# A change to a kernel

A Trainium2 kernel in raw Bass. Each change is traced through the code before it is run; then its result is given, and at the end why.

## The inputs

The reference program's inputs, by name, type and shape:

~~~text
x: float32 [3125, 128]
src: int32 [103125]
dst: int32 [103125]
edge_attr_32: float32 [103125, 32]
edge_attr_64: float32 [103125, 64]
edge_weight: float32 [103125]
L0_gnn_weight: float32 [128, 128]
L0_gnn_bias: float32 [128]
L1_gnn_rad_w0: float32 [64, 256]
L1_gnn_rad_b0: float32 [256]
L1_gnn_rad_w1: float32 [256, 128]
L1_gnn_rad_b1: float32 [128]
L1_gnn_sph_w0: float32 [32, 256]
L1_gnn_sph_b0: float32 [256]
L1_gnn_sph_w1: float32 [256, 128]
L1_gnn_sph_b1: float32 [128]
L1_gnn_wq: float32 [128, 128]
L1_gnn_wk: float32 [128, 128]
L1_gnn_wv: float32 [128, 128]
~~~

## The kernel

This version passes the check below. Parts that the changes do not touch are left out, as marked.

~~~python
from contextlib import ExitStack
import concourse.bass as bass
from concourse import mybir
P = 128
WIN = 64
TILES = 4
GE = P * TILES
HEADS, HD = 8, 16
RAD, SPH, HID = 64, 32, 256
EPS = 1e-5
AVG_NEIGHBORS = 16.0
UNROLL = 4
FIRST, LAST = 3, 2
CHUNK = 4
F32 = mybir.dt.float32
F32R = mybir.dt.float32r
BF16 = mybir.dt.bfloat16
I32 = mybir.dt.int32
ALU = mybir.AluOpType
ACT = mybir.ActivationFunctionType
AX = mybir.AxisListType
class Step:
    def __init__(self, c, unroll=1, i=0, p=0, total=0):
        self.c, self.unroll, self.i, self.p, self.total = c, unroll, i, p, total
    @property
    def n(self):
        return self.i * self.unroll + self.c
    @property
    def tick(self):
        return self.p * self.total + self.n
    def before(self, k):
        return isinstance(self.n, int) and self.n < k
    def is_last(self, k=1):
        return isinstance(self.n, int) and self.n >= self.total - k
    def slot(self, k):
        return self.c % k
    def round(self, k):
        per_pass = (self.total - self.slot(k) + k - 1) // k
        return self.p * per_pass + self.i * (self.unroll // k) + self.c // k
    def __add__(self, d):
        return Step(self.c + d, self.unroll, self.i, self.p, self.total)
    def __sub__(self, d):
        return self + (-d)
class MlpSemaphores:
    def __init__(self, sem, sems, w):
        self.s_x = sems(f"s_x_{w}_", 2)
        self.s_hi = sem(f"s_hi_{w}")
        self.s_lo = sem(f"s_lo_{w}")
        self.s_l1 = sem(f"s_l1_{w}")
        self.s_silu = sem(f"s_silu_{w}")
        self.s_w = sem(f"s_w_{w}")
def run_steps(eng, total, step, p=0):
    turns = (total - FIRST - LAST) // UNROLL
    assert FIRST + turns * UNROLL + LAST == total and turns > 0
    for c in range(FIRST):
        step(Step(c, p=p, total=total))
    with eng.Fori(0, turns) as i:
        for j in range(UNROLL):
            step(Step(FIRST + j, UNROLL, i, p, total))
    for c in range(total - LAST, total):
        step(Step(c, p=p, total=total))
def at(eng, value):
    return value if isinstance(value, int) else eng.snap(value)
def ds(start, size):
    return bass.DynSlice(start, size)
def build(nc, x, x_pad, src_idx, src_e, dst_e, dst_row, dst_first, cut_e, rad_t, sph_t, w_l0, b_l0, rad_w0, rad_b0,
          rad_w1, rad_b1, sph_w0, sph_b0, sph_w1, sph_b1, wq, wk, wv, out):
    N, D = x.shape
    NB = x_pad.shape[1]
    NP = NB * P
    G = dst_row.shape[0]
    COLS = G * TILES
    WINDOWS = NP // WIN
    PAIRS = G // 2
    DEG_COLS = 18
    DEG_STEPS = -(-COLS // DEG_COLS)
    DEG_STEPS += (FIRST + LAST - DEG_STEPS) % UNROLL
    CHUNKS = -(-NB // CHUNK)
    XS_DVE = 0, NB * 3 // 10, NB * 6 // 10
    XS_ACT = NB * 6 // 10, NB * 8 // 10, NB
    HI = NP // WIN
    with ExitStack() as ctx:
        def sb(name, shape, dt=F32):
            return ctx.enter_context(nc.sbuf_tensor(name, shape, dt))
        def sem(name):
            return ctx.enter_context(nc.semaphore(name))
        def sems(name, k):
            return [sem(f"{name}{i}") for i in range(k)]
        first_d = nc.dram_tensor("first_d", (1, PAIRS), F32).ap()
        relrow_d = nc.dram_tensor("relrow_d", (G, GE), BF16).ap()
        xs_d = nc.dram_tensor("xs_d", (NP, D), F32).ap()
        kv_d = nc.dram_tensor("kv_d", (NP, 2 * D), F32).ap()
        w_d = nc.dram_tensor("w_d", (PAIRS * P, TILES * D), F32).ap()
        q_d = nc.dram_tensor("q_d", (3, NP + WIN, D), BF16).ap()
        acc = sb("acc", [P, NP + WIN])
        nodes = sb("nodes", [P, NB, D])
        gath = sb("gath", [P, 4, TILES * 2 * D])
        idx = sb("idx", [P, 4, 2 * TILES], I32)
        onehot = sb("onehot", [P, 2, 2 * TILES, WIN])
        onehot_t = sb("onehot_t", [P, 2, GE], BF16)
        relrow_sb = sb("relrow_sb", [P, 4, GE], BF16)
        qwin = sb("qwin", [P, 2, 2, D], BF16)
        xraw = sb("xraw", [RAD, 2, 2, GE])
        xsplit = sb("xsplit", [P, 2, 2, GE], F32R)
        hid = sb("hid", [P, 2, 4, GE])
        prod = sb("prod", [P, 2, TILES * D])
        w_sb = sb("w_sb", [P, 2, TILES * D])
        msg = sb("msg", [P, 2, TILES, D])
# ... lines 109 to 112 left out
        cut = sb("cut", [P, COLS])
        relrow0 = sb("relrow0", [PAIRS, 2, GE])
        relrow = sb("relrow", [PAIRS, 2, GE], BF16)
        base_f = sb("base_f", [P, PAIRS])
        base_i = sb("base_i", [1, PAIRS], I32)
        off = sb("off", [P, 1])
        passes_i = sb("passes_i", [1, 1], I32)
        iota_win = sb("iota_win", [P, WIN])
        iota_part = sb("iota_part", [P, 1])
        ident = sb("ident", [P, P])
        ones = sb("ones", [P, P])
        ones_bf = sb("ones_bf", [3, P], BF16)
        small = sb("small", [P, 16])
        dinv = sb("dinv", [P, NB])
        deg = sb("deg", [P, NB])
        w_l0_sb = sb("w_l0_sb", [P, D])
        b_l0_sb = sb("b_l0_sb", [P, D])
# ... lines 130 to 142 left out
        q_rest = sb("q_rest", [P, CHUNK * D])
        meanvar = sb("meanvar", [P, NB, 2])
        rstd = sb("rstd", [P, NB])
        src_i = sb("src_i", [P, COLS], I32)
        dig_i = sb("dig_i", [P, 2, COLS], I32)
        dig = sb("dig", [P, 2, DEG_STEPS * DEG_COLS], BF16)
        iota_dig = sb("iota_dig", [P, WIN, DEG_COLS], BF16)
        iota_tmp = sb("iota_tmp", [P, WIN, DEG_COLS])
        lo_hot = sb("lo_hot", [P, 4, WIN, DEG_COLS], BF16)
        hi_hot = sb("hi_hot", [P, 4, HI, DEG_COLS], BF16)
        dst_ei = sb("dst_ei", [P, COLS], I32)
        dst_rowi = sb("dst_rowi", [PAIRS, 2, GE], I32)
        dst_f = sb("dst_f", [P, COLS])
        xs_sb = gath[:, :, :].rearrange("p a b -> p (a b)")[:, 0:NB * D].rearrange("p (b f) -> p b f", b=NB)
        x_raw = hid[:, :, :, :].rearrange("p a b c -> p (a b c)")[:, 0:NB * D].rearrange("p (b f) -> p b f", b=NB)
        kv_out = gath[:, :, :].rearrange("p c (b f) -> p c b f", b=CHUNK)
        def blocks(c):
            return range(CHUNK * c, min(NB, CHUNK * (c + 1)))
        bank = [ctx.enter_context(nc.psum_tensor(f"bank{i}", [P, 512], F32)) for i in range(8)]
        hid_ps = bank[0:4]
        w_ps = bank[4]
        q_ps = bank[5:7]
        sum_ps = bank[7]
        sum1_ps = bank[5:7]
        s_dst = sem("s_dst")
        s_src = sem("s_src")
        s_wts = sem("s_wts")
        s_const = sem("s_const")
        s_first = sem("s_first")
        s_firstb = sem("s_firstb")
        s_pre = sem("s_pre")
        s_set = sem("s_set")
        s_viol = sem("s_viol")
        s_hot = sem("s_hot")
        s_degmm = sem("s_degmm")
# ... lines 178 to 215 left out
        s_qw = sems("s_qw", 2)
# ... lines 217 to 239 left out
        WEIGHTS = 16 * 19
        def chunks_in(slot, k):
            return len(range(slot, CHUNKS, k))
        block = ctx.enter_context(nc.Block())
        def passes(eng):
            return eng.value_load(passes_i[0:1, 0:1], min_val=1, max_val=WINDOWS)
        @block.sync
        def _(sp):
            sp.dma_start(src_i[:, :], src_e).then_inc(s_src, 16)
            sp.dma_start(base_i[:, :], dst_first).then_inc(s_dst, 16)
            sp.dma_start(dst_ei[:, :], dst_e).then_inc(s_dst, 16)
# ... lines 251 to 259 left out
            for j in range(4):
                sp.dma_start(w0_raw[j * SPH:(j + 1) * SPH, 1, :], sph_w0).then_inc(s_wts, 16)
            for j, b in enumerate((rad_b0, sph_b0)):
                sp.dma_start(b0[:, 2 * j:2 * j + 2], b.rearrange("(c p) -> p c", p=P),
                             allow_slow_non_contiguous=True).then_inc(s_wts, 16)
            for j, w in enumerate((rad_w1, sph_w1)):
                sp.dma_start(w1[:, 2 * j:2 * j + 2, :], w.rearrange("(c p) f -> p c f", p=P)).then_inc(s_wts, 16)
            for j, b in enumerate((rad_b1, sph_b1)):
                sp.dma_start(b1_row[0:1, j, :], b.rearrange("(o f) -> o f", o=1)).then_inc(s_wts, 16)
            sp.wait_ge(s_set, SET.first)
            sp.dma_start(first_d, base_f[0:1, :]).then_inc(s_first, 16)
            sp.wait_ge(s_first, 16)
            sp.dma_start(base_f[:, :], first_d[0, :].partition_broadcast(P)).then_inc(s_firstb, 16)
            sp.wait_ge(s_set, SET.b1)
            sp.dma_start(b1_bf[:, :], b1_parts[0:1, :, :]).then_inc(s_b1, 16)
            xs_rows = xs_d.rearrange("(b p) f -> p b f", p=P)
# ... lines 276 to 284 left out
            def load_features(s, mlp, odd):
                edge = at(sp, (s.n * 2 + odd) * GE)
                if not s.before(2):
                    sp.wait_ge(mlp.s_lo, (s - 2).tick + 1)
                sp.dma_start(xraw[:, s.slot(2), 0, :], rad_t[:, ds(edge, GE)]).then_inc(mlp.s_x[s.slot(2)], 16)
                for j in range(2):
                    sp.dma_start(xraw[j * SPH:(j + 1) * SPH, s.slot(2), 1, :],
                                 sph_t[:, ds(edge, GE)]).then_inc(mlp.s_x[s.slot(2)], 16)
            def load_idx(s, s_idx, s_gath):
                first = at(sp, s.n * 2)
                if not s.before(4):
                    for j in range(2):
                        sp.wait_ge(s_gath[2 * s.slot(2) + j], ((s - 4).round(2) + 1) * 16 * TILES)
                sp.dma_start(idx[:, s.slot(4), :].rearrange("p (j t) -> p j t", j=2),
                             src_idx[:, ds(first, 2), :]).then_inc(s_idx[s.slot(4)], 16)
            def store_weights(s):
                row = at(sp, s.n * P)
                sp.wait_ge(s_wcopy, s.tick + 1)
                sp.dma_start(w_d[ds(row, P), :],
                             w_sb[:, s.slot(2), :]).then_inc(s_wstore[s.slot(2)], 16)
            def sweep1(s):
                load_idx(s, s_idx1, s_gath1)
                load_features(s, mlp1, 0)
                if not s.before(3):
                    store_weights(s - 3)
                if s.is_last():
                    store_weights(s - 2)
                    store_weights(s - 1)
                    store_weights(s)
# ... lines 314 to 320 left out
            for c in range(CHUNKS):
                n, rows = len(blocks(c)), slice(blocks(c)[0] * P, (blocks(c)[-1] + 1) * P)
                sp.wait_ge(s_projc, blocks(c)[-1] // 2 + 1)
                sp.dma_start(kv_d[rows, :].rearrange("(b p) f -> p b f", p=P),
                             kv_out[:, c % 4, 0:n, :]).then_inc(s_kvt[c % 4], 16)
                sp.wait_ge(s_lo, c + 1)
                for part in range(3):
                    sp.dma_start(q_d[part, rows, :].rearrange("(b p) f -> p b f", p=P),
                                 q_parts[:, c % 4, part, 0:n * D].rearrange("p (b f) -> p b f", f=D)
                                 ).then_inc(s_qt[c % 4], 16)
                    if c == 1:
                        sp.dma_start(q_d[part, NP:NP + WIN, :],
                                     q_parts[0:WIN, 1, part, 0:D]).then_inc(s_qt[1], 16)
            def sweep2(s):
                a, h = s.slot(2), slice(2 * s.slot(2), 2 * s.slot(2) + 2)
                load_idx(s, s_idx2, s_gath2)
                if s.before(1):
                    load_features(s, mlp2, 1)
                    load_features(s + 1, mlp2, 1)
                elif not s.before(2):
                    load_features(s, mlp2, 1)
                if s.before(1):
                    sp.wait_ge(s_pass2, s.p * 4 + 2)
                    sp.dma_start(relrow_d.rearrange("(p j) e -> p j e", j=2), relrow[:, :, :]).then_inc(s_relrow, 16)
                    sp.wait_ge(s_relrow, s.p * 16 + 16)
                row, first = at(sp, s.n * P), at(sp, s.n * 2)
                if not s.before(2):
                    sp.wait_ge(s_hott, (s - 2).tick * 2 + 2)
                sp.dma_start(relrow_sb[:, h, :],
                             relrow_d[ds(first, 2), :].partition_broadcast(P)).then_inc(s_rr[a], 16)
                base = sp.value_load(base_i[0:1, ds(s.n, 1)], min_val=0, max_val=NP - 1)
                if not s.before(2):
                    sp.wait_ge(s_q, (s - 2).tick * 2 + 2)
                if s.before(1):
                    for j in range(4):
                        sp.wait_ge(s_qt[j], 48 * (chunks_in(j, 4) + (j == 1)))
                for part, to in enumerate((qwin[0:WIN, a, 0, :], qwin[WIN:2 * WIN, a, 0, :], qwin[0:WIN, a, 1, :])):
                    sp.dma_start(to, q_d[part, ds(base, WIN), :]).then_inc(s_qw[a], 16)
                if not s.before(2):
                    sp.wait_ge(s_qkw, (s - 2).tick * 2 + 1)
                sp.dma_start(w_sb[:, a, :],
                             w_d[ds(row, P), :]).then_inc(s_wload[a], 16)
            with sp.Fori(0, n_pass) as p:
                run_steps(sp, PAIRS, sweep2, p)
# ... lines 365 to 371 left out
                                 nodes[:, full[0]:full[-1] + 1, :]).then_inc(s_out, 16)
            if N % P:
                sp.dma_start(out[N // P * P:N, :], nodes[0:N % P, N // P, :]).then_inc(s_out, 16)
            sp.wait_ge(s_out, 16 * (-(-(N // P) // CHUNK) + (1 if N % P else 0)))
        @block.gpsimd
        def _(pool):
            pool.iota(iota_tmp[:, :, :], [[1, WIN], [0, DEG_COLS]], base=0, channel_multiplier=0,
                      allow_small_or_imprecise_dtypes=True).then_inc(s_const, 1)
            pool.memset(dig[:, :, COLS:DEG_STEPS * DEG_COLS], 255.0).then_inc(s_const, 1)
            pool.iota(iota_win[:, :], [[1, WIN]], base=0, channel_multiplier=0,
                      allow_small_or_imprecise_dtypes=True).then_inc(s_const, 1)
            pool.wait_ge(s_const, 3)
            for j in range(P // WIN):
                pool.iota(iota_part[j * WIN:(j + 1) * WIN, :], [[0, 1]], base=0, channel_multiplier=1,
                          allow_small_or_imprecise_dtypes=True).then_inc(s_const, 1)
            pool.wait_ge(s_const, 5)
            pool.memset(ones[:, :], 1.0).then_inc(s_const, 1)
            pool.memset(ones_bf[:, :], 1.0).then_inc(s_const, 1)
            pool.memset(ident[:, :], 0.0).then_inc(s_const, 1)
            pool.wait_ge(s_const, 8)
            pool.affine_select(out=ident[:, :], in_=ident[:, :], compare_op=ALU.not_equal, fill=1.0, base=0,
                               pattern=[[-1, P]], channel_multiplier=1).then_inc(s_const, 1)
            pool.memset(acc[:, :], 0.0).then_inc(s_const, 1)
            done = [0]
            def step(ins):
                done[0] += 1
                ins.then_inc(s_set, 1)
                return done[0]
            def step_wait(v):
                pool.wait_ge(s_set, v)
# ... lines 402 to 441 left out
            def gather(s, s_idx, s_gath, used, table, width):
                pool.wait_ge(s_idx[s.slot(4)], s.round(4) * 16 + 16)
                for j in range(2):
                    k = 2 * s.slot(2) + j
                    if not s.before(2):
                        pool.wait_ge(*used(s - 2, j))
                    pool.sem_inc(s_go, 1)
                    for t in range(TILES):
                        pool.indirect_dma_start(gath[:, k, t * width:(t + 1) * width], None, table,
                                                bass.IndirectOffsetOnAxis(ap=idx[:, s.slot(4), j * TILES + t:j * TILES + t + 1], axis=0)
                                                ).then_inc(s_gath[k], 16)
            def used1(s, j):
                return s_sum1, s.tick + 1
            def used2(s, j):
                return s_msg, s.tick * 2 + j + 1
# ... lines 457 to 467 left out
        def _(act):
            act.wait_ge(s_pre, PRE.deg)
            act.activation(dinv[:, :], dinv[:, :], ACT.Sqrt).then_inc(s_degp, 1)
            act.wait_ge(s_wts, WEIGHTS)
# ... lines 472 to 478 left out
            def split_hi(s, mlp):
                act.wait_ge(mlp.s_x[s.slot(2)], (s.round(2) + 1) * 48)
                if not s.before(2):
                    act.wait_ge(mlp.s_l1, ((s - 2).tick + 1) * 4)
                act.activation(xsplit[0:RAD, s.slot(2), :, :], xraw[:, s.slot(2), :, :], ACT.Copy).then_inc(mlp.s_hi, 1)
            def silu(s, mlp):
                for c in range(4):
                    act.wait_ge(mlp.s_l1, s.tick * 4 + c + 1)
                    if c == 0 and not s.before(2):
                        act.wait_ge(mlp.s_w, (s - 2).tick + 1)
                    act.activation(hid[:, s.slot(2), c, :], hid_ps[c][:, :], ACT.Silu,
                                   bias=b0[:, c:c + 1]).then_inc(mlp.s_silu, 1)
            def activate(s, mlp):
                if s.before(1):
                    split_hi(s, mlp)
                    split_hi(s + 1, mlp)
                    silu(s, mlp)
                if not s.is_last(2):
                    split_hi(s + 2, mlp)
                if not s.is_last():
                    silu(s + 1, mlp)
            def sweep1(s):
                activate(s, mlp1)
                act.wait_ge(mlp1.s_w, s.tick + 1)
                if not s.before(2):
                    act.wait_ge(s_wstore[s.slot(2)], ((s - 2).round(2) + 1) * 16)
                act.activation(w_sb[:, s.slot(2), :], w_ps[:, :], ACT.Copy).then_inc(s_wcopy, 1)
            with act.Fori(0, n_pass) as p:
# ... lines 507 to 510 left out
            def root(c, s_var, s_std):
                act.wait_ge(s_var, c + 1)
                r = rstd[:, blocks(c)[0]:blocks(c)[-1] + 1]
                act.activation(r, r, ACT.Sqrt).then_inc(s_std, 1)
            def scaled(c, s_shift, s_norm):
                act.wait_ge(s_shift, c + 1)
                for b in blocks(c):
                    act.activation(nodes[:, b, :], nodes[:, b, :], ACT.Identity, bias=shift[:, b:b + 1],
                                   scale=rstd[:, b:b + 1]).then_inc(s_norm, 1)
            def copy_transposes(c):
                act.wait_ge(s_tr, c + 1)
                if c >= 2:
                    act.wait_ge(s_proj, blocks(c - 2)[-1] + 1)
                cols = slice(0, len(blocks(c)) * P)
                act.activation(x_t[:, c % 2, cols], bank[2 + c % 2][:, cols], ACT.Copy).then_inc(s_trc, 1)
            def q_hi(c):
                cols = slice(0, len(blocks(c)) * D)
                act.wait_ge(s_projq, c + 1)
                if c >= 4:
                    act.wait_ge(s_qt[c % 4], 48 * (c // 4) + (48 if c % 4 == 1 else 0))
                act.activation(q_parts[:, c % 4, 0, cols], bank[4 + c % 2][:, cols], ACT.Copy).then_inc(s_hi, 1)
            def q_mid(c):
                cols = slice(0, len(blocks(c)) * D)
                act.wait_ge(s_rest, c + 1)
                act.activation(q_parts[:, c % 4, 1, cols], q_rest[:, cols], ACT.Copy).then_inc(s_mid, 1)
            def copy_kv(c):
                if c >= 4:
                    act.wait_ge(s_kvt[c % 4], c // 4 * 16)
                for b in blocks(c)[::2]:
                    n = min(2, NB - b)
                    act.wait_ge(s_proj, b + n)
                    act.activation(kv_out[:, c % 4, b % CHUNK:b % CHUNK + n, :].rearrange("p b f -> p (b f)"),
                                   bank[6 + b // 2 % 2][:, 0:n * 2 * D], ACT.Copy).then_inc(s_projc, 1)
            root(0, s_var, s_std)
            root(1, s_var, s_std)
# ... lines 546 to 568 left out
        def _(pe):
            def count(s):
                b = s.slot(4)
                pe.wait_ge(s_hot, s.n + 1)
                for t in range(DEG_COLS):
                    one = isinstance(s.n, int)
                    mm = pe.matmul(bank[1][0:WIN, 0:HI], lo_hot[:, b, :, t], hi_hot[:, b, :, t],
                                   start=(one and s.n == 0 and t == 0),
                                   stop=(one and s.n == DEG_STEPS - 1 and t == DEG_COLS - 1),
                                   skip_group_check=True)
                mm.then_inc(s_degmm, 1)
            run_steps(pe, DEG_STEPS, count)
            pe.wait_ge(s_const, 9)
            pe.wait_ge(s_pre, PRE.viol)
            pe.matmul(bank[0][:, 0:1], ones[:, :], small[:, 2:3], start=True, stop=True).then_inc(s_viol, 1)
            pe.wait_ge(s_pre, PRE.passes)
            n_pass = passes(pe)
            pe.wait_ge(s_wts, WEIGHTS)
            pe.wait_ge(s_set, SET.all)
            pe.wait_ge(s_b1, 16)
            def layer1(s, mlp):
                b = s.slot(2)
                pe.wait_ge(mlp.s_lo, s.tick + 1)
                for c in range(4):
                    if not s.before(1):
                        pe.wait_ge(mlp.s_silu, (s - 1).tick * 4 + c + 1)
                    m, cols = c // 2, slice((c % 2) * P, (c % 2) * P + P)
                    mm = pe.matmul(hid_ps[c][:, :], w0_hi[:, m, cols], xsplit[:, b, m, :], start=True, stop=(m == 1))
                    if m == 0:
                        mm = pe.matmul(hid_ps[c][:, :], w0_lo[:, m, cols], xsplit[:, b, m, :], start=False, stop=True)
                    mm.then_inc(mlp.s_l1, 1)
            def layer2(s, mlp, s_read, per_step):
                b = s.slot(2)
                if not s.before(1):
                    pe.wait_ge(s_read, s.tick * per_step)
                pe.matmul(w_ps[:, :], ones_bf[:, :], b1_bf[:, :], start=True, stop=False, skip_group_check=True)
                for c in range(4):
                    pe.wait_ge(mlp.s_silu, s.tick * 4 + c + 1)
                    for t in range(TILES):
                        mm = pe.matmul(w_ps[:, t * D:(t + 1) * D], hid[:, b, c, t * P:(t + 1) * P], w1[:, c, :],
                                       start=False, stop=(c == 3), skip_group_check=True)
                mm.then_inc(mlp.s_w, 1)
            def sum1(s):
                b = s.slot(2)
# ... lines 613 to 615 left out
                for j in range(2):
                    k = 2 * b + j
                    pe.wait_ge(s_gath1[k], (s.round(2) + 1) * 16 * TILES)
                    for t in range(TILES):
                        mm = pe.matmul(sum1_ps[b][:, 0:WIN], gath[:, k, t * D:(t + 1) * D],
                                       onehot[:, b, j * TILES + t, :], start=(j == 0 and t == 0),
                                       stop=(j == 1 and t == TILES - 1))
                mm.then_inc(s_sum1, 1)
            def sweep1(s):
                if s.before(1):
                    layer1(s, mlp1)
                if not s.is_last():
                    layer1(s + 1, mlp1)
                layer2(s, mlp1, s_wcopy, 1)
                sum1(s)
# ... lines 631 to 634 left out
            def convolve(c):
                if c >= 2:
                    pe.wait_ge(s_row, blocks(c - 2)[-1] + 1)
                for b in blocks(c):
                    at = b % CHUNK * D
                    mm = pe.matmul(bank[c % 2][:, at:at + D], acc[:, b * P:(b + 1) * P], w_l0_sb[:, :],
                                   start=True, stop=True, skip_group_check=True)
                mm.then_inc(s_conv, 1)
            def transpose(c):
                if c >= 2:
                    pe.wait_ge(s_trc, c - 1)
                for b in blocks(c):
                    pe.wait_ge(s_norm, b + 1)
                    at = b % CHUNK * P
                    mm = pe.transpose(bank[2 + c % 2][:, at:at + P], nodes[:, b, :], ident[:, :])
                mm.then_inc(s_tr, 1)
            def project(c):
                pe.wait_ge(s_trc, c + 1)
                if c >= 2:
                    pe.wait_ge(s_rest, c - 1)
                for b in blocks(c):
                    at = b % CHUNK * P
                    mm = pe.matmul(bank[4 + c % 2][:, at:at + D], x_t[:, c % 2, at:at + P], wqkv[:, 0:D],
                                   start=True, stop=True, skip_group_check=True)
                mm.then_inc(s_projq, 1)
                for b in blocks(c):
                    if b >= 4 and b % 2 == 0:
                        pe.wait_ge(s_projc, b // 2 - 1)
                    at, to = b % CHUNK * P, b % 2 * 2 * D
                    pe.matmul(bank[6 + b // 2 % 2][:, to:to + 2 * D], x_t[:, c % 2, at:at + P], wqkv[:, D:3 * D],
                              start=True, stop=True, skip_group_check=True).then_inc(s_proj, 1)
            convolve(0)
            convolve(1)
# ... lines 668 to 672 left out
                    project(c - 1)
            project(CHUNKS - 1)
            pe.wait_ge(s_projc, (NB + 1) // 2)
            def expand_q(s, j):
                pe.wait_ge(s_hott, s.tick * 2 + j + 1)
                if j == 0:
                    pe.wait_ge(s_qw[s.slot(2)], (s.round(2) + 1) * 48)
                if not s.before(1):
                    pe.wait_ge(s_qk, (s - 1).tick * 2 + j + 1)
                for t in range(TILES):
                    to, edges = q_ps[j][:, t * D:(t + 1) * D], slice(t * P, (t + 1) * P)
                    pe.matmul(to, onehot_t[:, j, edges], qwin[:, s.slot(2), 0, :], start=True, stop=False,
                              skip_group_check=True)
                    mm = pe.matmul(to, onehot_t[0:WIN, j, edges], qwin[0:WIN, s.slot(2), 1, :], start=False, stop=True,
                                   skip_group_check=True)
                mm.then_inc(s_q, 1)
            def sum2(s, j):
                pe.wait_ge(s_msg, s.tick * 2 + j + 1)
                if j == 0 and not s.before(1):
                    pe.wait_ge(s_acc2, s.tick)
                for t in range(TILES):
                    mm = pe.matmul(sum_ps[:, 0:WIN], msg[:, j, t, :], onehot[:, s.slot(2), j * TILES + t, :],
                                   start=(j == 0 and t == 0), stop=(j == 1 and t == TILES - 1),
                                   skip_group_check=True)
                mm.then_inc(s_sum2, 1)
            def sweep2(s):
                if s.before(1):
                    layer1(s, mlp2)
                    expand_q(s, 0)
                    expand_q(s, 1)
                if not s.is_last():
                    layer1(s + 1, mlp2)
                if not s.before(1):
                    sum2(s - 1, 1)
                layer2(s, mlp2, s_qkw, 2)
                if not s.is_last():
                    expand_q(s + 1, 0)
                sum2(s, 0)
                if not s.is_last():
                    expand_q(s + 1, 1)
                else:
                    sum2(s, 1)
# ... lines 715 to 717 left out
            for c in range(CHUNKS):
                if c >= 2:
                    pe.wait_ge(s_frow, c - 1)
                for b in blocks(c):
                    at = b % CHUNK * P
                    mm = pe.transpose(bank[c % 2][:, at:at + P], acc[:, b * P:(b + 1) * P], ident[:, :])
                mm.then_inc(s_ftr, 1)
        @block.vector
        def _(dve):
            done = [0]
            def pre(ins):
                done[0] += 1
                ins.then_inc(s_pre, 1)
                return done[0]
            def pre_wait(v):
                dve.wait_ge(s_pre, v)
            def pair_bcast(row):
                return row.unsqueeze(2).to_broadcast([P, PAIRS, 2 * TILES])
            def by_pair(t):
                return t.rearrange("p (g t) -> p g t", t=2 * TILES)
            dve.wait_ge(s_const, 2)
            pre(dve.tensor_copy(iota_dig[:, :, :], iota_tmp[:, :, :]))
            dve.wait_ge(s_src, 16)
            pre(dve.tensor_scalar(dig_i[:, 0, :], src_i[:, :], WIN - 1, None, ALU.bitwise_and))
            v = pre(dve.tensor_scalar(dig_i[:, 1, :], src_i[:, :], WIN.bit_length() - 1, None, ALU.logical_shift_right))
            pre_wait(v)
            v = pre(dve.tensor_copy(dig[:, :, 0:COLS], dig_i[:, :, :]))
            pre_wait(v)
            def hots(s):
                b = s.slot(4)
                if not s.before(4):
                    dve.wait_ge(s_degmm, (s - 4).n + 1)
                for j, (hot, w) in enumerate(((lo_hot, WIN), (hi_hot, HI))):
                    digits = dig[:, j, ds(s.n * DEG_COLS, DEG_COLS)].unsqueeze(1).to_broadcast([P, w, DEG_COLS])
                    last = dve.tensor_tensor(hot[:, b, :, :], digits, iota_dig[:, 0:w, :], ALU.is_equal)
                last.then_inc(s_hot, 1)
            run_steps(dve, DEG_STEPS, hots)
            dve.wait_ge(s_set, SET.rel)
            pre(dve.tensor_reduce(small[:, 0:1], rel[:, :], AX.X, ALU.max))
            pre(dve.tensor_reduce(small[:, 1:2], rel[:, :], AX.X, ALU.min))
            dve.wait_ge(s_degmm, DEG_STEPS)
            by_half = bank[1][0:WIN, 0:HI].rearrange("p (b h) -> p h b", h=2)
            pre(dve.tensor_copy(deg[0:WIN, :], by_half[:, 0, :]))
            v = pre(dve.tensor_copy(deg[WIN:P, :], by_half[:, 1, :]))
            pre_wait(v)
            v = pre(dve.tensor_scalar(dinv[:, :], deg[:, :], 1.0, None, ALU.max))
            assert v == PRE.deg, v
            dve.wait_ge(s_degp, 1)
            v = pre(dve.reciprocal(dinv[:, :], dinv[:, :]))
            pre_wait(v)
            v = pre(dve.scalar_tensor_tensor(out=dinv[:, :], in0=deg[:, :], scalar=0.5, in1=dinv[:, :],
                                             op0=ALU.is_gt, op1=ALU.mult))
            assert v == PRE.dinv, v
            dve.wait_ge(s_wts, WEIGHTS)
# ... lines 772 to 788 left out
            assert v == PRE.passes, v
            v = pre(dve.tensor_scalar(base_f[:, :], base_f[:, :], small[:, 3:4], None, ALU.mult))
            v_rb = pre(dve.tensor_scalar(small[0:PAIRS, 4:5], relrow0[:, 0, 0:1], small[0:PAIRS, 3:4], None, ALU.mult))
            pre_wait(v)
            pre(dve.tensor_tensor(by_pair(rel0[:, :]), by_pair(dst_f[:, :]), pair_bcast(base_f[:, :]), ALU.subtract))
            pre_wait(v_rb)
            pre(dve.tensor_scalar(relrow0[:, :, :], relrow0[:, :, :], small[0:PAIRS, 4:5], None, ALU.subtract))
            dve.wait_ge(s_const, 10)
            dve.wait_ge(s_set, SET.all)
            v = pre(dve.memset(off[:, :], 0.0))
            pre_wait(v)
            n_pass = passes(dve)
            def start_pass(p, s_pass, rows):
                steps = 4 if rows else 3
                if rows:
                    dve.tensor_scalar(relrow[:, :, :], relrow0[:, :, :], off[0:PAIRS, 0:1], None,
                                      ALU.subtract).then_inc(s_pass, 1)
                dve.tensor_scalar(base_i[:, :], base_f[0:1, :], off[0:1, 0:1], None, ALU.add).then_inc(s_pass, 1)
                dve.tensor_scalar(rel[:, :], rel0[:, :], off[:, 0:1], None, ALU.subtract).then_inc(s_pass, 1)
                dve.wait_ge(s_pass, p * steps + steps - 1)
                dve.tensor_scalar(off[:, :], off[:, :], float(WIN), None, ALU.add).then_inc(s_pass, 1)
                dve.wait_ge(s_pass, p * steps + steps)
            def one_hot(s):
                at = rel[:, ds(s.n * 2 * TILES, 2 * TILES)].unsqueeze(2).to_broadcast([P, 2 * TILES, WIN])
                nodes_in = iota_win[:, :].unsqueeze(1).to_broadcast([P, 2 * TILES, WIN])
                return dve.tensor_tensor(onehot[:, s.slot(2), :, :], at, nodes_in, ALU.is_equal)
            def split_lo(s, mlp):
                dve.wait_ge(mlp.s_hi, s.tick + 1)
                dve.tensor_tensor(xsplit[RAD:P, s.slot(2), :, :], xraw[:, s.slot(2), :, :],
                                  xsplit[0:RAD, s.slot(2), :, :].bitcast(F32), ALU.subtract).then_inc(mlp.s_lo, 1)
            bases = [None] * UNROLL
            def load_base(s):
                if isinstance(s.n, int):
                    bases[0] = dve.value_load(base_i[0:1, s.n - 1:s.n], min_val=0, max_val=NP - 1)
                elif s.c == FIRST:
                    _, bases[:] = nc.values_load_multi_w_load_instructions(
                        base_i[0:1, ds(s.n - 1, UNROLL)], engines=[mybir.EngineType.DVE], min_val=0, max_val=NP - 1,
                        skip_runtime_bounds_check_because="base_i holds node numbers")
                else:
                    bases.append(bases.pop(0))
            def add_window(s, ps, value, s_sum, s_acc):
                dve.wait_ge(s_sum, value)
                if not s.before(1):
                    dve.wait_ge(s_acc, s.tick)
                here = acc[:, ds(bases[0], WIN)]
                dve.tensor_tensor(here, here, ps[:, 0:WIN], ALU.add).then_inc(s_acc, 1)
# ... lines 835 to 867 left out
            def variance(c, s_mv, s_var):
                own = slice(blocks(c)[0], blocks(c)[-1] + 1)
                dve.wait_ge(s_mv, own.stop)
                dve.tensor_scalar(rstd[:, own], meanvar[:, own, 1], EPS, None, ALU.add).then_inc(s_var, 1)
            def inverse(c, s_std, s_inv):
                own = slice(blocks(c)[0], blocks(c)[-1] + 1)
                dve.wait_ge(s_std, c + 1)
                dve.reciprocal(rstd[:, own], rstd[:, own]).then_inc(s_inv, 1)
            def layer0_row(b):
                if b % CHUNK == 0:
                    dve.wait_ge(s_conv, b // CHUNK + 1)
                at = b % CHUNK * D
                dve.scalar_tensor_tensor(out=nodes[:, b, :], in0=bank[b // CHUNK % 2][:, at:at + D],
                                         scalar=dinv[:, b:b + 1], in1=nodes[:, b, :],
                                         op0=ALU.mult, op1=ALU.add).then_inc(s_row, 1)
            def scale_and_shift(c, s_std, s_inv, s_shift):
                own = slice(blocks(c)[0], blocks(c)[-1] + 1)
                inverse(c, s_std, s_inv)
                dve.wait_ge(s_inv, c + 1)
                dve.scalar_tensor_tensor(out=shift[:, own], in0=meanvar[:, own, 0], scalar=-1.0, in1=rstd[:, own],
                                         op0=ALU.mult, op1=ALU.mult).then_inc(s_shift, 1)
            def split_q(c):
                cols = slice(0, len(blocks(c)) * D)
                dve.wait_ge(s_hi, c + 1)
                if c >= 1:
                    dve.wait_ge(s_lo, c)
                dve.tensor_tensor(q_rest[:, cols], bank[4 + c % 2][:, cols], q_parts[:, c % 4, 0, cols],
                                  ALU.subtract).then_inc(s_rest, 1)
                dve.wait_ge(s_mid, c + 1)
                dve.tensor_tensor(q_parts[:, c % 4, 2, cols], q_rest[:, cols], q_parts[:, c % 4, 1, cols],
                                  ALU.subtract).then_inc(s_lo, 1)
            for c in range(2):
                statistics(c, layer0_row, s_row, lambda b: b + 1, s_bn, s_mv)
                variance(c, s_mv, s_var)
            scale_and_shift(0, s_std, s_inv, s_shift)
            for c in range(CHUNKS + 1):
# ... lines 904 to 908 left out
                if c >= 1:
                    split_q(c - 1)
            v_off = pre(dve.memset(off[:, :], 0.0))
            def one_hot_t(s, j):
                dve.wait_ge(s_rr[s.slot(2)], (s.round(2) + 1) * 16)
                if not s.before(1):
                    dve.wait_ge(s_q, (s - 1).tick * 2 + j + 1)
                dve.tensor_scalar(onehot_t[:, j, :], relrow_sb[:, 2 * s.slot(2) + j, :], iota_part[:, :], None,
                                  ALU.is_equal).then_inc(s_hott, 1)
            def sweep2(s):
                kv = [gath[:, 2 * s.slot(2) + j, :].rearrange("p (t c f) -> p t c f", t=TILES, c=2) for j in range(2)]
                def times_k(j):
                    dve.wait_ge(s_gath2[2 * s.slot(2) + j], (s.round(2) + 1) * 16 * TILES)
                    dve.wait_ge(s_q, s.tick * 2 + j + 1)
                    dve.tensor_tensor(prod[:, j, :].rearrange("p (t f) -> p t f", t=TILES), kv[j][:, :, 0, :],
                                      q_ps[j][:, :].rearrange("p (t f) -> p t f", t=TILES), ALU.mult).then_inc(s_qk, 1)
                def times_w(j):
                    dve.wait_ge(s_qk, s.tick * 2 + j + 1)
                    if j == 0:
                        dve.wait_ge(s_wload[s.slot(2)], (s.round(2) + 1) * 16)
                        w = w_sb[:, s.slot(2), :]
                    else:
                        dve.wait_ge(mlp2.s_w, s.tick + 1)
                        w = w_ps[:, :]
                    dve.tensor_tensor(prod[:, j, :], prod[:, j, :], w, ALU.mult).then_inc(s_qkw, 1)
                def head_sums(j):
                    dve.wait_ge(s_qkw, s.tick * 2 + j + 1)
                    dve.tensor_reduce(red[:, j, :, :].rearrange("p t h -> p (t h)"),
                                      prod[:, j, :].rearrange("p (h d) -> p h d", d=HD), AX.X, ALU.add).then_inc(s_red, 1)
                def times_cutoff(j):
                    weight = cut[:, ds(s.n * 2 * TILES + j * TILES, TILES)].unsqueeze(2).to_broadcast([P, TILES, HEADS])
                    dve.wait_ge(s_red, s.tick * 2 + j + 1)
                    dve.tensor_tensor(alpha[:, j, :, :], red[:, j, :, :], weight, ALU.mult).then_inc(s_al, 1)
                def message(j):
                    a = alpha[:, j, :, :].unsqueeze(3).to_broadcast([P, TILES, HEADS, HD])
                    dve.wait_ge(s_al, s.tick * 2 + j + 1)
                    dve.tensor_tensor(msg[:, j, :, :].rearrange("p t (h d) -> p t h d", d=HD),
                                      kv[j][:, :, 1, :].rearrange("p t (h d) -> p t h d", d=HD), a,
                                      ALU.mult).then_inc(s_msg, 1)
                if s.before(1):
                    split_lo(s, mlp2)
# ... lines 950 to 974 left out
                message(1)
                if s.is_last():
                    load_base(s + 1)
                    add_window(s, sum_ps, s.tick * 2 + 2, s_sum2, s_acc2)
            pre_wait(v_off)
            dve.wait_ge(s_clear, 1)
            with dve.Fori(0, n_pass) as p:
                start_pass(p, s_pass2, True)
                run_steps(dve, PAIRS, sweep2, p)
                dve.wait_ge(s_acc2, p * PAIRS + PAIRS)
            def layer1_row(b):
                if b % CHUNK == 0:
                    c = b // CHUNK
                    rows = nodes[:, b:blocks(c)[-1] + 1, :].rearrange("p b f -> p (b f)")
                    dve.wait_ge(s_ftr, c + 1)
                    dve.tensor_tensor(rows, rows, bank[c % 2][:, 0:len(blocks(c)) * D], ALU.add).then_inc(s_frow, 1)
            for c in range(CHUNKS):
                statistics(c, layer1_row, s_frow, lambda b: b // CHUNK + 1, s_fbn, s_fmv)
# ... lines 993 to 997 left out
    deg = 9
# ... lines 999 to 1003 left out
    first = 1
# ... lines 1005 to 1007 left out
def _pad(a, n, fill):
    import numpy as np
    out = np.full((n,) + a.shape[1:], fill, a.dtype)
    out[:a.shape[0]] = a
    return out
def kernel(**inputs):
# ... lines 1014 to 1023 left out
    def columns(v):
        return np.ascontiguousarray(v.reshape(-1, P).T)
# ... lines 1026 to 1043 left out
    args = {k: nc.dram_tensor(f"in_{k}", v.shape, mybir.dt.from_np(v.dtype), kind="ExternalInput").ap()
            for k, v in arrays.items()}
    args["out"] = nc.dram_tensor("out_0", a["x"].shape, F32, kind="ExternalOutput").ap()
# ... lines 1047 to 1050 left out
~~~

## The check

Each version is built for the chip and then run in the instruction-level simulator with its race detector on. The run must end, and the outputs must be finite and agree with the reference within bounds. A version can fail by a data race, a semaphore race, a deadlock, NaN or inf, wrong values, a read of memory that it has not written, or a refusal by the build. The simulator fills memory that was never written with NaN and refuses most reads of bytes that still belong to an earlier tile.

## Change 1, to the kernel above

~~~diff
--- before.py
+++ after.py
@@ -2,7 +2,9 @@
 import concourse.bass as bass
 from concourse import mybir
 P = 128
-WIN = 64
+WIN = 42
+PARTS = 3
+DIGITS = 64
 TILES = 4
 GE = P * TILES
 HEADS, HD = 8, 16
@@ -70,7 +72,8 @@
     NP = NB * P
     G = dst_row.shape[0]
     COLS = G * TILES
-    WINDOWS = NP // WIN
+    WINDOWS = -(-NP // WIN)
+    QROWS = PARTS * WIN
     PAIRS = G // 2
     DEG_COLS = 18
     DEG_STEPS = -(-COLS // DEG_COLS)
@@ -78,7 +81,7 @@
     CHUNKS = -(-NB // CHUNK)
     XS_DVE = 0, NB * 3 // 10, NB * 6 // 10
     XS_ACT = NB * 6 // 10, NB * 8 // 10, NB
-    HI = NP // WIN
+    HI = NP // DIGITS
     with ExitStack() as ctx:
         def sb(name, shape, dt=F32):
             return ctx.enter_context(nc.sbuf_tensor(name, shape, dt))
@@ -91,7 +94,7 @@
         xs_d = nc.dram_tensor("xs_d", (NP, D), F32).ap()
         kv_d = nc.dram_tensor("kv_d", (NP, 2 * D), F32).ap()
         w_d = nc.dram_tensor("w_d", (PAIRS * P, TILES * D), F32).ap()
-        q_d = nc.dram_tensor("q_d", (3, NP + WIN, D), BF16).ap()
+        q_d = nc.dram_tensor("q_d", (NP + WIN, PARTS, D), BF16).ap()
         acc = sb("acc", [P, NP + WIN])
         nodes = sb("nodes", [P, NB, D])
         gath = sb("gath", [P, 4, TILES * 2 * D])
@@ -99,7 +102,7 @@
         onehot = sb("onehot", [P, 2, 2 * TILES, WIN])
         onehot_t = sb("onehot_t", [P, 2, GE], BF16)
         relrow_sb = sb("relrow_sb", [P, 4, GE], BF16)
-        qwin = sb("qwin", [P, 2, 2, D], BF16)
+        qwin = sb("qwin", [P, 2, D], BF16)
         xraw = sb("xraw", [RAD, 2, 2, GE])
         xsplit = sb("xsplit", [P, 2, 2, GE], F32R)
         hid = sb("hid", [P, 2, 4, GE])
@@ -119,6 +122,7 @@
         passes_i = sb("passes_i", [1, 1], I32)
         iota_win = sb("iota_win", [P, WIN])
         iota_part = sb("iota_part", [P, 1])
+        iota_row = sb("iota_row", [1, WIN, PARTS])
         ident = sb("ident", [P, P])
         ones = sb("ones", [P, P])
         ones_bf = sb("ones_bf", [3, P], BF16)
@@ -146,9 +150,9 @@
         src_i = sb("src_i", [P, COLS], I32)
         dig_i = sb("dig_i", [P, 2, COLS], I32)
         dig = sb("dig", [P, 2, DEG_STEPS * DEG_COLS], BF16)
-        iota_dig = sb("iota_dig", [P, WIN, DEG_COLS], BF16)
-        iota_tmp = sb("iota_tmp", [P, WIN, DEG_COLS])
-        lo_hot = sb("lo_hot", [P, 4, WIN, DEG_COLS], BF16)
+        iota_dig = sb("iota_dig", [P, DIGITS, DEG_COLS], BF16)
+        iota_tmp = sb("iota_tmp", [P, DIGITS, DEG_COLS])
+        lo_hot = sb("lo_hot", [P, 4, DIGITS, DEG_COLS], BF16)
         hi_hot = sb("hi_hot", [P, 4, HI, DEG_COLS], BF16)
         dst_ei = sb("dst_ei", [P, COLS], I32)
         dst_rowi = sb("dst_rowi", [PAIRS, 2, GE], I32)
@@ -168,6 +172,7 @@
         s_src = sem("s_src")
         s_wts = sem("s_wts")
         s_const = sem("s_const")
+        s_part = sem("s_part")
         s_first = sem("s_first")
         s_firstb = sem("s_firstb")
         s_pre = sem("s_pre")
@@ -266,6 +271,8 @@
                 sp.dma_start(w1[:, 2 * j:2 * j + 2, :], w.rearrange("(c p) f -> p c f", p=P)).then_inc(s_wts, 16)
             for j, b in enumerate((rad_b1, sph_b1)):
                 sp.dma_start(b1_row[0:1, j, :], b.rearrange("(o f) -> o f", o=1)).then_inc(s_wts, 16)
+            sp.wait_ge(s_const, 4)
+            sp.dma_start(iota_part[0:QROWS, :], iota_row[0:1, :, :].rearrange("o n t -> o (n t)")).then_inc(s_part, 16)
             sp.wait_ge(s_set, SET.first)
             sp.dma_start(first_d, base_f[0:1, :]).then_inc(s_first, 16)
             sp.wait_ge(s_first, 16)
@@ -324,12 +331,12 @@
                 sp.dma_start(kv_d[rows, :].rearrange("(b p) f -> p b f", p=P),
                              kv_out[:, c % 4, 0:n, :]).then_inc(s_kvt[c % 4], 16)
                 sp.wait_ge(s_lo, c + 1)
-                for part in range(3):
-                    sp.dma_start(q_d[part, rows, :].rearrange("(b p) f -> p b f", p=P),
+                for part in range(PARTS):
+                    sp.dma_start(q_d[rows, part, :].rearrange("(b p) f -> p b f", p=P),
                                  q_parts[:, c % 4, part, 0:n * D].rearrange("p (b f) -> p b f", f=D)
                                  ).then_inc(s_qt[c % 4], 16)
                     if c == 1:
-                        sp.dma_start(q_d[part, NP:NP + WIN, :],
+                        sp.dma_start(q_d[NP:NP + WIN, part, :],
                                      q_parts[0:WIN, 1, part, 0:D]).then_inc(s_qt[1], 16)
             def sweep2(s):
                 a, h = s.slot(2), slice(2 * s.slot(2), 2 * s.slot(2) + 2)
@@ -354,8 +361,9 @@
                 if s.before(1):
                     for j in range(4):
                         sp.wait_ge(s_qt[j], 48 * (chunks_in(j, 4) + (j == 1)))
-                for part, to in enumerate((qwin[0:WIN, a, 0, :], qwin[WIN:2 * WIN, a, 0, :], qwin[0:WIN, a, 1, :])):
-                    sp.dma_start(to, q_d[part, ds(base, WIN), :]).then_inc(s_qw[a], 16)
+                first = at(sp, base * PARTS)
+                sp.dma_start(qwin[0:QROWS, a, :],
+                             q_d.rearrange("n t f -> (n t) f")[ds(first, QROWS), :]).then_inc(s_qw[a], 16)
                 if not s.before(2):
                     sp.wait_ge(s_qkw, (s - 2).tick * 2 + 1)
                 sp.dma_start(w_sb[:, a, :],
@@ -375,20 +383,19 @@
             sp.wait_ge(s_out, 16 * (-(-(N // P) // CHUNK) + (1 if N % P else 0)))
         @block.gpsimd
         def _(pool):
-            pool.iota(iota_tmp[:, :, :], [[1, WIN], [0, DEG_COLS]], base=0, channel_multiplier=0,
+            pool.iota(iota_tmp[:, :, :], [[1, DIGITS], [0, DEG_COLS]], base=0, channel_multiplier=0,
                       allow_small_or_imprecise_dtypes=True).then_inc(s_const, 1)
             pool.memset(dig[:, :, COLS:DEG_STEPS * DEG_COLS], 255.0).then_inc(s_const, 1)
             pool.iota(iota_win[:, :], [[1, WIN]], base=0, channel_multiplier=0,
                       allow_small_or_imprecise_dtypes=True).then_inc(s_const, 1)
             pool.wait_ge(s_const, 3)
-            for j in range(P // WIN):
-                pool.iota(iota_part[j * WIN:(j + 1) * WIN, :], [[0, 1]], base=0, channel_multiplier=1,
-                          allow_small_or_imprecise_dtypes=True).then_inc(s_const, 1)
-            pool.wait_ge(s_const, 5)
+            pool.iota(iota_row[:, :, :], [[PARTS, WIN], [0, PARTS]], base=0, channel_multiplier=0,
+                      allow_small_or_imprecise_dtypes=True).then_inc(s_const, 1)
+            pool.wait_ge(s_const, 4)
             pool.memset(ones[:, :], 1.0).then_inc(s_const, 1)
             pool.memset(ones_bf[:, :], 1.0).then_inc(s_const, 1)
             pool.memset(ident[:, :], 0.0).then_inc(s_const, 1)
-            pool.wait_ge(s_const, 8)
+            pool.wait_ge(s_const, 7)
             pool.affine_select(out=ident[:, :], in_=ident[:, :], compare_op=ALU.not_equal, fill=1.0, base=0,
                                pattern=[[-1, P]], channel_multiplier=1).then_inc(s_const, 1)
             pool.memset(acc[:, :], 0.0).then_inc(s_const, 1)
@@ -572,13 +579,13 @@
                 pe.wait_ge(s_hot, s.n + 1)
                 for t in range(DEG_COLS):
                     one = isinstance(s.n, int)
-                    mm = pe.matmul(bank[1][0:WIN, 0:HI], lo_hot[:, b, :, t], hi_hot[:, b, :, t],
+                    mm = pe.matmul(bank[1][0:DIGITS, 0:HI], lo_hot[:, b, :, t], hi_hot[:, b, :, t],
                                    start=(one and s.n == 0 and t == 0),
                                    stop=(one and s.n == DEG_STEPS - 1 and t == DEG_COLS - 1),
                                    skip_group_check=True)
                 mm.then_inc(s_degmm, 1)
             run_steps(pe, DEG_STEPS, count)
-            pe.wait_ge(s_const, 9)
+            pe.wait_ge(s_const, 8)
             pe.wait_ge(s_pre, PRE.viol)
             pe.matmul(bank[0][:, 0:1], ones[:, :], small[:, 2:3], start=True, stop=True).then_inc(s_viol, 1)
             pe.wait_ge(s_pre, PRE.passes)
@@ -676,14 +683,12 @@
             def expand_q(s, j):
                 pe.wait_ge(s_hott, s.tick * 2 + j + 1)
                 if j == 0:
-                    pe.wait_ge(s_qw[s.slot(2)], (s.round(2) + 1) * 48)
+                    pe.wait_ge(s_qw[s.slot(2)], (s.round(2) + 1) * 16)
                 if not s.before(1):
                     pe.wait_ge(s_qk, (s - 1).tick * 2 + j + 1)
                 for t in range(TILES):
                     to, edges = q_ps[j][:, t * D:(t + 1) * D], slice(t * P, (t + 1) * P)
-                    pe.matmul(to, onehot_t[:, j, edges], qwin[:, s.slot(2), 0, :], start=True, stop=False,
-                              skip_group_check=True)
-                    mm = pe.matmul(to, onehot_t[0:WIN, j, edges], qwin[0:WIN, s.slot(2), 1, :], start=False, stop=True,
+                    mm = pe.matmul(to, onehot_t[0:QROWS, j, edges], qwin[0:QROWS, s.slot(2), :], start=True, stop=True,
                                    skip_group_check=True)
                 mm.then_inc(s_q, 1)
             def sum2(s, j):
@@ -738,8 +743,8 @@
             dve.wait_ge(s_const, 2)
             pre(dve.tensor_copy(iota_dig[:, :, :], iota_tmp[:, :, :]))
             dve.wait_ge(s_src, 16)
-            pre(dve.tensor_scalar(dig_i[:, 0, :], src_i[:, :], WIN - 1, None, ALU.bitwise_and))
-            v = pre(dve.tensor_scalar(dig_i[:, 1, :], src_i[:, :], WIN.bit_length() - 1, None, ALU.logical_shift_right))
+            pre(dve.tensor_scalar(dig_i[:, 0, :], src_i[:, :], DIGITS - 1, None, ALU.bitwise_and))
+            v = pre(dve.tensor_scalar(dig_i[:, 1, :], src_i[:, :], DIGITS.bit_length() - 1, None, ALU.logical_shift_right))
             pre_wait(v)
             v = pre(dve.tensor_copy(dig[:, :, 0:COLS], dig_i[:, :, :]))
             pre_wait(v)
@@ -747,7 +752,7 @@
                 b = s.slot(4)
                 if not s.before(4):
                     dve.wait_ge(s_degmm, (s - 4).n + 1)
-                for j, (hot, w) in enumerate(((lo_hot, WIN), (hi_hot, HI))):
+                for j, (hot, w) in enumerate(((lo_hot, DIGITS), (hi_hot, HI))):
                     digits = dig[:, j, ds(s.n * DEG_COLS, DEG_COLS)].unsqueeze(1).to_broadcast([P, w, DEG_COLS])
                     last = dve.tensor_tensor(hot[:, b, :, :], digits, iota_dig[:, 0:w, :], ALU.is_equal)
                 last.then_inc(s_hot, 1)
@@ -756,9 +761,9 @@
             pre(dve.tensor_reduce(small[:, 0:1], rel[:, :], AX.X, ALU.max))
             pre(dve.tensor_reduce(small[:, 1:2], rel[:, :], AX.X, ALU.min))
             dve.wait_ge(s_degmm, DEG_STEPS)
-            by_half = bank[1][0:WIN, 0:HI].rearrange("p (b h) -> p h b", h=2)
-            pre(dve.tensor_copy(deg[0:WIN, :], by_half[:, 0, :]))
-            v = pre(dve.tensor_copy(deg[WIN:P, :], by_half[:, 1, :]))
+            by_half = bank[1][0:DIGITS, 0:HI].rearrange("p (b h) -> p h b", h=2)
+            pre(dve.tensor_copy(deg[0:DIGITS, :], by_half[:, 0, :]))
+            v = pre(dve.tensor_copy(deg[DIGITS:P, :], by_half[:, 1, :]))
             pre_wait(v)
             v = pre(dve.tensor_scalar(dinv[:, :], deg[:, :], 1.0, None, ALU.max))
             assert v == PRE.deg, v
@@ -793,7 +798,7 @@
             pre(dve.tensor_tensor(by_pair(rel0[:, :]), by_pair(dst_f[:, :]), pair_bcast(base_f[:, :]), ALU.subtract))
             pre_wait(v_rb)
             pre(dve.tensor_scalar(relrow0[:, :, :], relrow0[:, :, :], small[0:PAIRS, 4:5], None, ALU.subtract))
-            dve.wait_ge(s_const, 10)
+            dve.wait_ge(s_const, 9)
             dve.wait_ge(s_set, SET.all)
             v = pre(dve.memset(off[:, :], 0.0))
             pre_wait(v)
@@ -801,8 +806,8 @@
             def start_pass(p, s_pass, rows):
                 steps = 4 if rows else 3
                 if rows:
-                    dve.tensor_scalar(relrow[:, :, :], relrow0[:, :, :], off[0:PAIRS, 0:1], None,
-                                      ALU.subtract).then_inc(s_pass, 1)
+                    dve.tensor_scalar(relrow[:, :, :], relrow0[:, :, :], off[0:PAIRS, 0:1], float(PARTS),
+                                      ALU.subtract, ALU.mult).then_inc(s_pass, 1)
                 dve.tensor_scalar(base_i[:, :], base_f[0:1, :], off[0:1, 0:1], None, ALU.add).then_inc(s_pass, 1)
                 dve.tensor_scalar(rel[:, :], rel0[:, :], off[:, 0:1], None, ALU.subtract).then_inc(s_pass, 1)
                 dve.wait_ge(s_pass, p * steps + steps - 1)
@@ -913,7 +918,7 @@
                 dve.wait_ge(s_rr[s.slot(2)], (s.round(2) + 1) * 16)
                 if not s.before(1):
                     dve.wait_ge(s_q, (s - 1).tick * 2 + j + 1)
-                dve.tensor_scalar(onehot_t[:, j, :], relrow_sb[:, 2 * s.slot(2) + j, :], iota_part[:, :], None,
+                dve.tensor_scalar(onehot_t[0:QROWS, j, :], relrow_sb[0:QROWS, 2 * s.slot(2) + j, :], iota_part[0:QROWS, :], None,
                                   ALU.is_equal).then_inc(s_hott, 1)
             def sweep2(s):
                 kv = [gath[:, 2 * s.slot(2) + j, :].rearrange("p (t c f) -> p t c f", t=TILES, c=2) for j in range(2)]
@@ -978,6 +983,7 @@
                     add_window(s, sum_ps, s.tick * 2 + 2, s_sum2, s_acc2)
             pre_wait(v_off)
             dve.wait_ge(s_clear, 1)
+            dve.wait_ge(s_part, 16)
             with dve.Fori(0, n_pass) as p:
                 start_pass(p, s_pass2, True)
                 run_steps(dve, PAIRS, sweep2, p)
~~~

### Trace

1. The hunks, in order.
- Constants: `WIN` goes from 64 to 42, with new `PARTS = 3` and `DIGITS = 64`.
- Sizes: `WINDOWS` rounds up, `QROWS` is 126, and `HI = NP // DIGITS`.
- `q_d` becomes `(NP + WIN, PARTS, D)`. `qwin` becomes `[P, 2, D]`. `iota_row` `[1, 42, 3]` is new, and the digit buffers use `DIGITS`. Semaphore `s_part` is new.
- SP: waits `s_const` 4 and fills `iota_part[0:QROWS]` by DMA. The q stores use the interleaved layout, and one window load replaces three.
- Pool: two `iota_part` iotas become one `iota_row` iota, and its waits are renumbered.
- PE: the degree matmul is sized by `DIGITS`, `s_const` 9 becomes 8, `s_qw` counts 16 per round, and one 126-row matmul replaces two.
- DVE: digits, `deg` halves, `s_const` 10 becomes 9, `relrow` is multiplied by 3, `one_hot_t` covers 126 partitions, and it waits on `s_part`.

2. Can the degree count have changed? `DIGITS - 1` is 63 and `DIGITS.bit_length() - 1` is 6, the old mask and shift. `lo_hot`, `iota_dig` and `iota_tmp` keep 64 digits. `bank[1][0:DIGITS, 0:HI]` has the old shape because HI is still NP/64, and `deg[DIGITS:P, :]` still starts at partition 64. The histogram is numerically the old one.

3. The `s_const` ledger. Increments are iota_tmp 1, dig memset 2, iota_win 3, iota_row 4, ones 5, ones_bf 6, ident 7, affine_select 8, acc memset 9. Pool waits 3 before iota_row, 4 before ones, and 7 before affine_select, which reads `ident`. PE waits 8 for the select and DVE waits 9 for `acc`. Could SP's wait for 4 be met by another increment? Only three exist before `pool.wait_ge(s_const, 3)`, and ones is issued after `pool.wait_ge(s_const, 4)`, so the fourth is iota_row alone. DVE's early wait for 2 precedes every renumbered increment. The printed waits agree. Any wait in a left-out region cannot be judged.

4. Does SP's new wait close a cycle? It stands before `sp.wait_ge(s_set, SET.first)`. The first four Pool instructions need only `s_const` increments made by Pool itself, so SP passes. `s_src`, `s_dst` and `s_wts` loads are already issued by then.

5. The new DMA: source `iota_row[0:1, :, :]` viewed as `o (n t)`, shape [1, 126]; destination `iota_part[0:QROWS, :]`, shape [126, 1]. Is the difference of shape legal? `sp.dma_start(b1_bf[:, :], b1_parts[0:1, :, :])` spreads one partition's row over three partitions with unlike shapes, and it builds. Here there are 126 elements on each side. The destination takes its partitions from dim 0 and the source stays inside one row, so the rule about later dims stepping partitions is not broken. Runs are 4 bytes and the source is contiguous. The flag `allow_slow_non_contiguous=True` stands on a load whose last dim steps by P, which this one does not do. The Trainium skill does not say how the builder judges a last dim of one element, so some doubt remains about a refusal.

6. Who orders `iota_part`? The write posts `s_part` 16, and that semaphore has one user. The printed reader is `one_hot_t`, called in sweep 2. DVE executes `dve.wait_ge(s_part, 16)` before that Fori. The Trainium skill's DMA page says that the full 16 means all data landed, so the read is ordered. Rows 126 and 127 stay unwritten, and the read is `iota_part[0:QROWS, :]`.

7. Values of the transposed one-hot. The iota pattern `[[PARTS, WIN], [0, PARTS]]` gives 3n at (n, t), hence 0,0,0,3,3,3,...,123,123,123. `relrow` is `(relrow0 - off) * 3.0`, stored in BF16. Does rounding make a false match?
- In the window, the values are 0 to 123, exact in bf16.
- The nearest value outside is 42*3 = 126, which is exact and unequal to 123.
- Larger ones are exact to 256, and beyond that they round to values no lower than 256.
- Negatives stay negative.
So each in-window edge marks exactly rows 3n, 3n+1 and 3n+2. The operand order matches `shift`'s two-operation form: scalar1 pointer, scalar2 immediate, then the two operations. A [P,1] pointer with an fp32 immediate is legal.

8. The q layout. Stores write `q_d[rows, part, :]`, so flattened row 3n+t holds part t of node n. The load starts at `base * PARTS` and takes 126 rows, which are nodes base to base+41 with all parts. For base 0 the rows are 0 to 125. For base 10 they are 30 to 155. At base NP-1 they end at 3NP-3+126 = 3NP+123, under 3NP+126. Were the tail rows written? `q_d[NP:NP + WIN, part, :]` takes `q_parts[0:WIN, 1, part, 0:D]` at c == 1, 42 rows for each part. Each chunk posts three stores and c == 1 posts three more, equal to `48 * (chunks_in(j, 4) + (j == 1))`. All of them land before the first window load. Reusing the name `first` happens after the `relrow_d` load has consumed its old value.

9. `s_qw` counts. Step 0 slot 0 posts 16 and PE waits 16. Step 1 slot 1 is the same. Step 2 slot 0 has round 1 and waits 32. The last step has the same one-to-one relation, and pass p adds `p * per_pass`. Can a second load of the slot be in flight? SP first waits `s_q` at `(s - 2).tick * 2 + 2`, which PE posts after its s-2 matmuls and hence after the previous `s_qw` wait. Step 0 of a later pass is held by `s_pass2` at `p * 4 + 2`. DVE reaches that only after `s_acc2` for the whole earlier pass, so qwin is free.

10. The matmul. Stationary `onehot_t[0:126, j, edges]` is 126 by 128 and moving `qwin[0:126, slot, :]` is 126 by 128, both bf16 starting at partition 0. Output is 128 columns of `q_ps[j]`. Each of the four column slices is a single matmul with start and stop. The Trainium skill's PSUM page says that a first matmul clears bits over the bank and leaves data in place. Since no slice accumulates later, earlier slices survive. The three parts now sum in the contraction, which equals the old two matmuls. PE reads no partition above 125, so the unwritten rows of `onehot_t` and `qwin` do no harm.

11. Is `onehot_t` protected from its next writer? `one_hot_t` waits `s_q` for `(s - 1).tick * 2 + j + 1`, posted by the last matmul of the new group. PE matmuls complete in program order, so the increment covers all four.

12. The 42-wide accumulation. `onehot` is `[P, 2, 8, 42]`, compared against `iota_win` of 42. `sum1_ps[b][:, 0:WIN]` and `sum_ps[:, 0:WIN]` are written and read at 42 columns. `here` is `acc[:, ds(bases[0], WIN)]`, which ends at or before NP-1+42, inside NP+42.

13. If destinations of a pair span more than 42 nodes, do results suffer? `WINDOWS` is the ceiling, so 42*WINDOWS covers NP. The last offset 42*(WINDOWS-1) is below NP, hence within the load bound NP-1. `passes` has the maximum `WINDOWS`. The lines choosing the pass count are left out. The printed `small[:, 3:4]` multiply gives base 0 in that mode, and windows 0, 42, 84, ... are disjoint, with no edge counted twice.

14. Space: `iota_row` adds 504 bytes, while `onehot` alone drops from 4096 to 2688 bytes and `qwin` halves. The total falls.

15. Weighing. No printed line gives a certain failure. The riskiest new access is DVE's read of `iota_part[0:QROWS, :]` after the one-partition-to-126 DMA, closed by `dve.wait_ge(s_part, 16)`. What remains is a builder objection to that 4-byte-run DMA, or a stale `s_const` or `WIN` use in an unseen line. The forecast is that the version passes.

Verdict before the run: it passes the check (chance of passing: 87 in 100).

### Result

The version passed the check. It also gave the right result on a Trainium2 chip.

## Why change 1 passed

A near version read memory that it had not written, or went out of bounds:

~~~text
RuntimeError: Attempt to read data for sbuf tensor iota_part (id: 32) accessed memory that's partially uninitialized
~~~

From that version to this one:

~~~diff
--- before.py
+++ after.py
@@ -919,5 +919,5 @@
                 if not s.before(1):
                     dve.wait_ge(s_q, (s - 1).tick * 2 + j + 1)
-                dve.tensor_scalar(onehot_t[:, j, :], relrow_sb[:, 2 * s.slot(2) + j, :], iota_part[:, :], None,
+                dve.tensor_scalar(onehot_t[0:QROWS, j, :], relrow_sb[0:QROWS, 2 * s.slot(2) + j, :], iota_part[0:QROWS, :], None,
                                   ALU.is_equal).then_inc(s_hott, 1)
             def sweep2(s):
~~~

The place where it could most easily have broken is `iota_part`. The old kernel filled all 128 partitions with two Pool iotas; the changed one fills it with one DMA into `iota_part[0:QROWS, :]`, and `QROWS = PARTS * WIN` is 3 * 42 = 126. Partitions 126 and 127 are never written in the printed code.

What keeps this right is the reader in `one_hot_t`, which takes `iota_part[0:QROWS, :]`, together with `dve.wait_ge(s_part, 16)` ahead of the sweep 2 loop. The near version read `iota_part[:, :]`, all 128 partitions, and the simulator refused it: "sbuf tensor iota_part ... partially uninitialized". The only differing lines are that one instruction, so the message pins the two unwritten rows.

Downstream, `expand_q` contracts over `onehot_t[0:QROWS, j, edges]` and `qwin[0:QROWS, s.slot(2), :]`, so rows 126 and 127 of neither tensor are read. On a chip the near version's two extra rows would reach only unread rows of `onehot_t`; that is inferred from these slices, not run.

The deciding rule, that a read such as this `tensor_scalar`'s may cover only written bytes, comes from the check's description and the message. That a full count of 16 means the DMA has landed comes from the Trainium skill's page on DMA.

The trace in hindsight. The forecast was right. Step 6 decided it: rows 126 and 127 stay unwritten and the read stops at `QROWS`; step 10 adds that PE reads no partition above 125. Step 7 is false in "operand order matches `shift`'s two-operation form": `shift` comes from `scalar_tensor_tensor` with `scalar=-1.0` and a tensor `in1`, whereas `relrow` uses `tensor_scalar` with a pointer scalar, then `float(PARTS)`. The arithmetic there is right. The pass settles step 5's doubt about the one-partition-to-126 DMA, for build and chip alike. Step 13 leaned on left-out lines for the choice of pass count, and step 3 could not see unprinted `s_const` waits; the pass shows no fault from either in the tested run.

To carry over. When a constant buffer's fill shrinks from all 128 partitions to a count such as 3 * 42 = 126, check that every later read of it, and of tensors derived from it, stops at that count.
